# A change to a kernel

A Trainium2 kernel in raw Bass. Each change is traced through the code before it is run; then its result is given, and at the end why.

## The inputs

The reference program's inputs, by name, type and shape:

~~~text
L0_attn_a_x: float32 [2, 1024, 128]
L0_attn_a_Wq: float32 [128, 128]
L0_attn_a_Wk: float32 [128, 128]
L0_attn_a_Wv: float32 [128, 128]
L0_attn_a_Wo: float32 [128, 128]
L0_attn_b_fwd_a_logit: float32 [128]
L0_attn_b_fwd_Wx: float32 [128, 128]
L0_attn_b_fwd_bx: float32 [128]
L0_attn_b_fwd_Wgx: float32 [128, 128]
L0_attn_b_fwd_bgx: float32 [128]
L0_attn_b_fwd_Wga: float32 [128, 128]
L0_attn_b_fwd_bga: float32 [128]
L0_attn_b_fwd_Wo: float32 [128, 128]
L0_attn_b_fwd_bo: float32 [128]
L0_attn_b_bwd_a_logit: float32 [128]
L0_attn_b_bwd_Wx: float32 [128, 128]
L0_attn_b_bwd_bx: float32 [128]
L0_attn_b_bwd_Wgx: float32 [128, 128]
L0_attn_b_bwd_bgx: float32 [128]
L0_attn_b_bwd_Wga: float32 [128, 128]
L0_attn_b_bwd_bga: float32 [128]
L0_attn_b_bwd_Wo: float32 [128, 128]
L0_attn_b_bwd_bo: float32 [128]
L0_attn_b_ld_W: float32 [128, 128]
L0_attn_b_ld_b: float32 [128]
L0_ffn_weight: float32 [128, 128]
L0_ffn_alpha: float32 [1]
L0_ffn_bias: float32 [128]
L1_attn_a_Wq: float32 [128, 128]
L1_attn_a_Wk: float32 [128, 128]
L1_attn_a_Wv: float32 [128, 128]
L1_attn_a_Wo: float32 [128, 128]
L1_attn_a_bo: float32 [128]
L1_attn_b_W_query: float32 [16, 128, 8]
L1_attn_b_W_key: float32 [16, 128, 8]
L1_attn_b_W_val: float32 [16, 128, 8]
L1_attn_b_W_out: float32 [16, 8, 128]
L1_ffn_Wg: float32 [128, 8]
L1_ffn_We: float32 [128, 128]
L1_ffn_be: float32 [128]
~~~

## The kernel

This version passes the check below. Parts that the changes do not touch are left out, as marked.

~~~python
from contextlib import ExitStack
import numpy as np
import concourse.bass as bass
from concourse import mybir
ALU = mybir.AluOpType
ACT = mybir.ActivationFunctionType
AX = mybir.AxisListType
F32 = mybir.dt.float32
BF16 = mybir.dt.bfloat16
F16 = mybir.dt.float16
P = 128
B, S = 2, 1024
N = B * S
NC = N // 512
NT = N // P
H, D = 16, 8
# ... lines 17 to 21 left out
WT = -(-S // QT)
# ... lines 23 to 28 left out
UNITS = B * H
KT = S // P
# ... lines 31 to 45 left out
WG = ((0, 4), (4, 4), (8, 3))
OW = 3 * QT
W_NAMES = ["wq0", "wk0", "wv0", "wo0", "f_x", "f_gx", "f_ga", "f_o", "b_x", "b_gx", "b_ga", "b_o", "ld",
# ... lines 49 to 53 left out
def build(nc, xT, weights, biases, wg, out, stages=8):
    with ExitStack() as ctx:
        def sb(name, shape, dt=F32):
            return ctx.enter_context(nc.sbuf_tensor(name, shape, dt))
        def sem(name):
            return ctx.enter_context(nc.semaphore(name))
        qw_dram = nc.dram_tensor("qw_dram", (4 * D, H, B * QW), BF16).ap()
        kw_dram = nc.dram_tensor("kw_dram", (4 * D, H, B * KW), BF16).ap()
        mw_dram = nc.dram_tensor("mw_dram", (UNITS, 32, P), BF16).ap()
        ow_dram = nc.dram_tensor("ow_dram", (B, H, 32, 4 * OW), F32).ap()
# ... lines 64 to 70 left out
        def bk(i):
            return wide[:, i, :] if i < 6 else bank[i - 6][:, :]
# ... lines 73 to 75 left out
        xp = sb("xp", [P, B, PADW])
        W = sb("W", [P, len(W_NAMES), P])
        bias = sb("bias", [P, len(B_NAMES)])
        wgs = sb("wgs", [P, E])
        ident = sb("ident", [P, P])
        identb = sb("identb", [P, P], BF16)
        ones = sb("ones", [P, P])
# ... lines 83 to 88 stand in the diff
        maskk = sb("maskk", [P, WT, QT], BF16)
        hmask = sb("hmask", [P, H])
        hmaskT = sb("hmaskT", [H, H, D + 1])
        rowsel = sb("rowsel", [P, P])
        mrow = sb("mrow", [P, 512])
        mtmp = sb("mtmp", [P, 512])
# ... lines 95 to 102 left out
        V = sb("V", [P, B * WT, H, D + 1])
        aT = sq
# ... lines 105 to 108 left out
        o = PAIRS * B * KW // 2
# ... lines 110 to 116 left out
        partf = [[blocks(t, 3 * S // 2 * i, S) for i in range(2)] for t in (scr, xcsq)]
# ... lines 118 to 122 left out
        KQs = sb("KQs", [P, PAIRS * B * QW], BF16)
# ... lines 124 to 129 left out
        onesb = sb("onesb", [P // 2, PAIRS * B * KW // 64], BF16)
        sel = sb("sel", [4 * H, 4, P])
        selw = sb("selw", [P, 8, P])
        denw = sb("denw", [P, B, P])
        q0f = sb("q0f", [P, B, 3])
        q0m = sb("q0m", [P, B, 3, H], BF16)
        s0 = [t[0:H, o - KW:o].rearrange("p (t k) -> p t k", t=WT) for t, o in ((scr, 6496), (xcsq, 2 * N))]
        s0s = sb("s0s", [H, B, 4])
        s0t = sb("s0t", [P, B, WT, H])
        o0 = sb("o0", [H, B, H, D + 1])
        o0s = sb("o0s", [H, B, D + 1])
        z0 = sb("z0", [H, B, H, D])
        q0x = sb("q0x", [H, B, 3])
        q0o = sb("q0o", [P, B])
# ... lines 144 to 146 left out
        tall = scr[:, 5 * S:5 * S + 256].rearrange("p (t j) -> p t j", j=32)
        parts = scr[:, 5 * S + 256:5 * S + 384].bitcast(BF16)
        rows = scr[:, 5 * S + 384:5 * S + 512].bitcast(BF16)
        quarter = scr[:, 5 * S + 512:5 * S + 768].bitcast(BF16).rearrange("p (g c) -> p g c", g=4)
        mgb = scr[:, 4 * S:5 * S]
# ... lines 152 to 168 left out
        x_new = sem("x_new")
# ... lines 170 to 184 left out
        ws_ready, ws_exp = sem("ws_ready"), sem("ws_exp")
        wv_done = sem("wv_done")
        w_den, w_in, w_rden = sem("w_den"), sem("w_in"), sem("w_rden")
# ... lines 188 to 196 left out
        pv_done, pv_evac = sem("pv_done"), sem("pv_evac")
# ... lines 198 to 201 left out
        rb_mm = sem("rb_mm")
        g0 = sem("g0")
        g0v = sem("g0v")
        g0a = sem("g0a")
        at_out, o_mm = sem("at_out"), sem("o_mm")
# ... lines 207 to 217 left out
        def w(name):
            return W[:, WI[name], :]
        def bcol(name):
            return bias[:, BI[name]:BI[name] + 1]
        def xch(t, c):
            return t[:, 512 * c:512 * c + 512]
# ... lines 224 to 310 left out
        def _(sp):
            for c in range(NC):
                sp.dma_start(xch(x, c), xT[:, 512 * c:512 * c + 512]).then_inc(x_loaded, 16)
# ... lines 314 to 331 left out
            def windowed_attention():
                def store(b, k):
                    sp.wait_ge(part3, 2 * len(WG) * b + len(WG) * (2 - k))
# ... lines 335 to 353 left out
                def heads_out(u):
                    b, p, r, h = place_w(u)
                    sp.wait_ge(pv_evac, u + 1)
                    sp.dma_start(ow_dram[b, h, :, :].rearrange("r (c q) -> c r q", c=4),
                                 ow[:, u % 4, :]).then_inc(o_out[u % 4], 16)
                def batch_in(b):
# ... lines 360 to 365 stand in the diff
                load_group(0)
                load_group(1)
                sp.wait_ge(win_const, 1)
                for u in range(AHEAD_W - 1):
                    turned(u, mw_dram[u, :, :])
                    if u:
# ... lines 372 to 375 left out
                for u in range(UNITS):
                    if u + AHEAD_W - 1 < UNITS:
                        turned(u + AHEAD_W - 1, mw_dram[u + AHEAD_W - 1, :, :])
                    if u + AHEAD_W - 2 < UNITS:
# ... lines 380 to 388 left out
                heads_out(UNITS - 2)
                heads_out(UNITS - 1)
                batch_in(1)
            def store_full(k, b, j, parts):
                dst = (qf_dram if k else kf_dram)[j * D:j * D + D, :, S * b:S * b + S].rearrange("d h c -> h d c")
                sp.dma_start(dst, parts[k][:, STORED[k][j], :]).then_inc(part_out[k], 16)
            def full_attentions():
                def load_group(g):
                    b, p0 = g // GROUPS, g % GROUPS * 2
                    for odd in range(2):
                        for k, (t, dram) in enumerate(((kop, kf_dram), (qop, qf_dram))):
                            rows_in(t[:, p0:p0 + 2, S * b:S * b + S], 64 * odd, k,
                                    dram[:, 2 * p0 + odd:2 * p0 + 4:2, S * b:S * b + S], op_in[2 * g + odd])
                def shift(i):
                    s, j = UNITS + i, UNITS + i // 2
                    b, y, p, r, h = place(i)
                    sp.wait_ge(nm_out[j % 4], 16 * (j // 4 + 1))
                    at, o = S * b + 512 * y, 8 * (i % 2)
                    sp.dma_start(qop[r + KR:r + KR + 2, p, at:at + 512],
                                 m_dram[i // 2, o:o + 8, :].rearrange("(a c) q -> a (c q)", a=2)).then_inc(nm_in[s % 8], 16)
                def pair(i):
                    turned(UNITS + i // 2, m_dram[i // 2, :, :])
                    shift(i)
                    shift(i + 1)
                def heads_out(i):
                    s = UNITS + i
                    sp.wait_ge(pv_evac, s + 1)
                    sp.dma_start(o_dram[i // H, i % H, :, :, :].rearrange("r c q -> c r q"), of[:, s % 4, :]).then_inc(o_out[s % 4], 16)
                def block_in(blk):
                    for j in range(4):
                        sp.wait_ge(o_out[j], 16 * (UNITS + H * (blk + 1)) // 4)
                    sp.dma_start(denf[:, blk % 4, :], o_dram[blk, :, D, :, :].rearrange("h c q -> c h q")).then_inc(o_den, 16)
                    at = 512 * (blk % 4)
                    sp.dma_start(aT[:, at:at + 512], o_dram[blk, :, 0:D, :, :].rearrange("h r c q -> h r (c q)")).then_inc(o_in[blk % 4], 16)
# ... lines 423 to 425 left out
                def sums_spread(blk):
# ... lines 427 to 430 left out
                    sp.dma_start(xc[:, at:at + 512], d_dram[blk, :, :, :].rearrange("h c q -> h (c q)").unsqueeze(1)
# ... lines 432 to 492 left out
        def _(pool):
# ... lines 494 to 561 left out
            def add_means(t):
                pool.wait_ge(mt_evac, t + 1)
                pool.tensor_tensor(mrow[:, :], mrow[:, :], mtmp[:, :], ALU.add).then_inc(mt_add, 1)
            if nst > 0:
                for u in range(UNITS):
                    pool.wait_ge(wx_read, len(WG) * (u + 1))
                    split_shift(u, nmw[0:QT, u % 4, :], QT, u, 0)
            def recurrent():
                pool.wait_ge(xn_ready, NC * 3)
                for c in range(NC):
                    pool.tensor_tensor(xch(x, c), xch(x, c), xn(c), ALU.add).then_inc(r_sum, 1)
                for n in range(2 * NC):
                    pool.wait_ge(r_decay, n + 1)
                    a = rb[:, 1, 512 * n:512 * n + 512]
                    pool.tensor_tensor(rc[:, 512 * n:512 * n + 512], a, a, ALU.mult).then_inc(r_square, 1)
                for i, (d, c) in enumerate(ORDER):
                    if c >= 2:
# ... lines 579 to 582 left out
                        pool.tensor_tensor(g, g, rc[:, 512 * n:512 * n + 512], ALU.mult).then_inc(r_drive, 1)
            pool.wait_ge(pv_evac, UNITS)
# ... lines 585 to 605 left out
            def chain(r, name):
                if name in ("div0", "div1"):
# ... lines 608 to 610 left out
                    pool.tensor_tensor(xch(aT, c), xch(aT, c), xch(xc, c), ALU.mult).then_inc(c_div, 1)
                if name in ("square1", "square2") and r != LAST:
                    pool.wait_ge(mx_read, m_index[r, "mean" + name[-1]] + 1)
                    for c in RUN_CHUNKS[r]:
                        pool.tensor_tensor(xch(sq, c), xch(xc, c), xch(xc, c), ALU.mult).then_inc(c_square, 1)
# ... lines 616 to 626 left out
                if name == "add" and r != LAST:
                    pool.wait_ge(mx_read, m_index[r, "gate"] + 1)
                    for c in RUN_CHUNKS[r]:
                        pool.tensor_tensor(xch(x, c), xch(x, c), xch(xc, c), ALU.add).then_inc(c_x, 1)
# ... lines 631 to 650 left out
        def _(pe):
            def mm(o, l, r, start=True, stop=True, **kw):
                return nc.tensor.matmul(o, l, r, start=start, stop=stop, **kw)
            def track(c, i, chunk):
                for g in range(4):
                    ins = mm(bk(TRACK)[32 * g:32 * g + 32, P * c:P * c + P], wmean[:, i:i + 1].broadcast_to((P, 32)),
                             chunk[:, P * g:P * g + P])
                if c == NC - 1:
                    ins.then_inc(mt_mm, 1)
            def layernorm(k, tracked, after=None):
                def mean(c):
                    if k == 0:
                        pe.wait_ge(x_loaded, 16 * (c + 1))
                    else:
                        pe.wait_ge(x_new, NC * (k - 1) + c + 1)
# ... lines 666 to 672 left out
                    mm(bk(MEAN[c % 2]), meanw[:, :], xch(x, c)).then_inc(ln_mean, 1)
# ... lines 674 to 707 left out
            def ternary():
                pe.wait_ge(tw, 1)
                pe.wait_ge(pv_evac, 7)
# ... lines 711 to 772 left out
            def zero_values():
                pe.wait_ge(g0v, 4)
# ... lines 775 to 780 left out
            def zero_column():
                pe.wait_ge(g0v, 14)
# ... lines 783 to 786 left out
            def keep_busy(count, o):
                cols = maskk[:, :, :].rearrange("p t k -> p (t k)")[:, 0:512]
                for _ in range(count):
                    mm(o, identb[:, :], cols)
            def windowed_attention():
# ... lines 792 to 812 left out
                def mask_scores(u, g):
# ... lines 814 to 820 left out
                    if n >= 3:
                        pe.wait_ge(ws_exp, n - 2)
                    mm(bk(3 + g)[:, 0:k * QT], identb[:, :], maskk[:, t:t + k, :].rearrange("p t k -> p (t k)"))
                def scores(u, g, y):
# ... lines 825 to 829 left out
                    if y == t + WG[g][1] - 1:
                        ins.then_inc(ws_ready, 1)
                def values(u):
                    b, p, r, h = place_w(u)
                    pe.wait_ge(ws_exp, len(WG) * (u + 1))
                    if u == 0:
                        pe.wait_ge(g0v, 4)
                    if u == 1:
                        pe.wait_ge(g0v, 6)
                    if u == 5:
                        pe.wait_ge(g0v, 15)
# ... lines 841 to 843 left out
                    if u >= 2:
                        pe.wait_ge(pv_evac, u - 1)
# ... lines 846 to 853 left out
                pe.wait_ge(g0v, 1)
                zero_scores(0)
                keep_busy(8, bk(7))
                for u in range(AHEAD_W):
                    for g, (t, k) in enumerate(WG):
# ... lines 859 to 861 left out
                        keep_busy(1, bk(7))
# ... lines 863 to 867 left out
                for u in range(UNITS):
                    ahead = u + AHEAD_W < UNITS
                    if u == 4:
                        zero_column()
                    if u % 6 == 3:
                        pe.wait_ge(pv_evac, u - 1)
                        keep_busy(12, bk(6 + u % 2))
                    for g, (t, k) in enumerate(WG):
# ... lines 876 to 886 left out
                values(UNITS - 1)
            def spread_means():
                pe.wait_ge(xn_ready, NC * 5)
                pe.wait_ge(mt_add, 4)
                for c in range(NC):
                    for g in range(4):
                        ins = mm(bk(g)[:, P * c:P * c + P], rowsel[32 * g:32 * g + 32, :],
                                 mrow[32 * g:32 * g + 32, P * c:P * c + P])
# ... lines 895 to 901 stand in the diff
                    return 2 * (n % 2)
                def score_entry(n):
                    if n >= 3:
                        pe.wait_ge(sc_exp, n - 2)
                    return bk(4 + n % 3)
                def maximum(i, c, half):
# ... lines 908 to 914 left out
                    q0 = S * b + 512 * y + P * c
                    k0 = S * b + 512 * half
# ... lines 917 to 919 left out
                def scores(i, t):
                    b, y, p, r, h = place(i)
                    if t == 0:
                        pe.wait_ge(nm_in[(UNITS + i) % 8], 16 * ((UNITS + i) // 8 + 1))
                    q0, k0 = S * b + 512 * y, S * b + P * t
                    mm(score_entry(s_index[i, t]), kop[r:r + KR + 2, p, k0:k0 + P],
                       qop[r:r + KR + 2, p, q0:q0 + 512]).then_inc(sc_ready, 1)
                def values(i, t):
# ... lines 928 to 930 left out
                    if t == 0:
                        pe.wait_ge(pv_evac, UNITS + i)
# ... lines 933 to 945 left out
                def fill(r, count):
                    if r == LAST:
                        keep_busy(count, bk(7))
                def chain(r, name):
# ... lines 950 to 960 left out
                    if name == "wo":
# ... lines 962 to 964 left out
                        for j, c in enumerate(chunks):
                            if r != LAST:
                                pe.wait_ge(c_div, 4 * (layer - 1) + c + 1)
                            ins = mm(wide[:, k + j, :], w("wo%d" % layer), xch(aT, c))
                    if name in ("mean1", "mean2"):
# ... lines 970 to 972 left out
                        for j, c in enumerate(chunks):
                            if name == "mean2":
                                pe.wait_ge(c_x, summed(r) + j + 1)
                            ins = mm(wide[:, k + j, :], meanw[:, :], xch(x, c))
# ... lines 977 to 984 left out
                    if name == "logits":
                        fill(r, FILL["logits"])
                        pe.wait_ge(mx_read, m_index[r, "norm1"] + 1)
                        for g in range(4):
                            ins = mm(wide[32 * g:32 * g + E, k, 0:32 * tiles], wgs[:, :],
                                     columns(xp[:, b, HALF:HALF + S], t0 % KT, tiles, g))
# ... lines 991 to 1012 left out
                for i in range(AHEAD):
                    for c in range(4):
                        for half in range(2):
                            maximum(i, c, half)
                        keep_busy(2, bk(7))
# ... lines 1018 to 1020 left out
                for tick in range(END):
# ... lines 1022 to 1027 left out
                    if tick == 4 * ALL_SLOTS:
                        for t in range(KT - LAG, KT):
                            values(ALL_SLOTS - 1, t)
                        pe.wait_ge(pv_evac, UNITS + ALL_SLOTS)
                    for r, name in steps_at(tick):
                        chain(r, name)
                    if LAG <= 2 * tick < KT * ALL_SLOTS:
                        for k in (2 * tick - LAG, 2 * tick + 1 - LAG):
                            values(k // KT, k % KT)
# ... lines 1037 to 1056 stand in the diff
                pe.wait_ge(xn_ready, NC * (1 + 2 * k) + c + 1)
                mm(bk(4 + c), tern[:, :], xn(c)).then_inc(f_mm, 1)
                if c == NC - 1:
                    for j in range(NC):
                        track(j, 2, xn(j))
            def recurrent_in(d, c):
# ... lines 1063 to 1067 left out
            def recurrent():
# ... lines 1069 to 1091 left out
                keep_busy(24, bk(7))
                outs(0, 0)
                keep_busy(5, bk(7))
                outs(1, 0)
                keep_busy(4, bk(7))
# ... lines 1097 to 1101 left out
                for c in range(NC):
                    track(c, 1, rb[:, 0, 512 * c:512 * c + 512])
# ... lines 1104 to 1116 left out
                if stage == 4:
                    layernorm(stage, stage)
                    spread_means()
                    project_full(1)
                    full_attentions()
        @block.scalar
# ... lines 1123 to 1128 stand in the diff
                        act.wait_ge(ln_cent, NC * MEANS[k] + c + 1)
                    else:
                        act.wait_ge(x_new, NC * (k - 1) + c + 1)
                    fn(xch(sq, c), xch(x, c), ACT.Square).then_inc(ln_sq, 1)
                def root(c):
                    act.wait_ge(ln_var, NC * k + c + 1)
                    fn(ln_std_s[:, P * c:P * c + P], bk(4 + c % 2)[:, 0:P], ACT.Sqrt, bias=epsc[:, 0:1]).then_inc(ln_std, 1)
                def keep_means():
                    act.wait_ge(mt_mm, tracked + 1)
# ... lines 1138 to 1145 stand in the diff
                    root(1)
                    square(3)
                    keep_means()
                else:
                    keep_means()
                    root(0)
# ... lines 1152 to 1156 left out
            def project_window():
                act.wait_ge(xn_ready, NC)
                for b in range(B):
                    act.copy(xwin[b][:, :, P - 1:P],
                             xp[:, b, HALF:HALF + 1].unsqueeze(1).broadcast_to((P, WT, 1))).then_inc(win_first, 1)
                def second(m, r, o):
                    act.wait_ge(residue, m + 1)
                    fn(o, r, ACT.Copy).then_inc(part2, 1)
                before = None
                m = 0
                for n, (kind, b, _, cols, at) in enumerate(chunks()):
                    src = bk(n % CBUF)[:, 0:cols]
                    act.wait_ge(proj_mm, n + 1)
                    if kind == "v":
                        fn(V[:, at:at + cols // P, :, 0:D], src.rearrange("p (t h d) -> p t h d", h=H, d=D),
                           ACT.Copy).then_inc(part_v, 1)
                    else:
                        k = int(kind == "q")
                        o = (partk, partq)[k][b][:, :, at:at + cols]
                        fn(o[:, 0, :], src, ACT.Copy).then_inc(part1, 1)
# ... lines 1177 to 1182 left out
            def project_full(layer):
                def second(k, c, m):
                    act.wait_ge(fp_res, m + 1)
                    fn(partf[c // 2][k][:, 1, 512 * (c % 2):512 * (c % 2) + 512], res[:, m % 3, :],
                       ACT.Copy).then_inc(fp_second, 1)
                before = None
                for n, (kind, c, m) in enumerate(halves(layer), 3 * NC * (layer - 1)):
                    act.wait_ge(fp_mm, n + 1)
                    src = bk(4 + n % CBUF)
                    if kind == "v":
                        fn(V[:, 4 * c:4 * c + 4, :, 0:D], src.rearrange("p (t h d) -> p t h d", h=H, d=D),
                           ACT.Copy).then_inc(fp_v, 1)
                    else:
                        k = int(kind == "q")
                        fn(partf[c // 2][k][:, 0, 512 * (c % 2):512 * (c % 2) + 512], src,
                           ACT.Copy).then_inc(fp_first, 1)
                    if before:
# ... lines 1200 to 1205 stand in the diff
                    for t in range(0, WT, 5):
                        k = min(5, WT - t)
                        n = min(k * QT, S - t * QT)
                        src = bk(3 + t // 5)[0:H, 0:n]
                        dst = s0[b][:, t:t + k, HALF:HALF + QT] if n == k * QT else s0[b][:, t, HALF:HALF + n]
                        if n == k * QT:
                            src = src.rearrange("p (t k) -> p t k", k=QT)
                        ins = fn(dst, src, ACT.Exp, bias=s0s[:, b, 1:2], scale=SCALE)
                    ins.then_inc(g0a, 1)
            def windowed_attention():
                for k in range(2):
                    act.wait_ge(partw_out[k], 64)
                def weights(u, g):
                    n = len(WG) * u + g
                    t, k = WG[g]
# ... lines 1221 to 1223 left out
                    fn(ptw[:, u % 4, QT * t:QT * (t + k)], bk(3 + g)[:, 0:k * QT], ACT.Exp,
                       scale=SCALE).then_inc(ws_exp, 1)
                def values_out(u):
# ... lines 1227 to 1229 left out
                    fn(ow[:, u % 4, :], bk(6 + u % 2)[:, 0:OW], ACT.Copy).then_inc(pv_evac, 1)
                for u in range(UNITS):
                    for g in range(len(WG)):
# ... lines 1233 to 1235 left out
                values_out(UNITS - 1)
            def full_attentions():
                def weights(i, t):
# ... lines 1239 to 1243 left out
                    fn(ptf[:, n % PTS, :], bk(4 + e % 3), ACT.Exp, scale=SCALE).then_inc(sc_exp, 1)
                def values_out(i):
                    s = UNITS + i
                    act.wait_ge(pv_done, KT * (i + 1))
                    act.wait_ge(o_out[s % 4], 16 * (s // 4))
                    fn(of[:, s % 4, :], bk(7)[:, 0:P], ACT.Copy).then_inc(pv_evac, 1)
                def chain(r, name):
                    chunks = RUN_CHUNKS[r]
                    ts = slice(4 * chunks[0], 4 * chunks[-1] + 4)
                    if name == "square1" and r == LAST:
                        act.wait_ge(mx_read, m_index[r, "mean1"] + 1)
                        for c in chunks:
                            fn(xch(sq, c), xch(xc, c), ACT.Square).then_inc(c_square, 1)
                    if name == "exp":
                        act.wait_ge(mx_read, m_index[r, "logits"] + 1)
                        v = me[:, ts, :]
                        fn(v, v, ACT.Exp).then_inc(c_exp, 1)
                    if name in ("we0", "we1"):
# ... lines 1262 to 1265 left out
                        fn(mgb[:, 512 * j:512 * j + 512], bk(4 + e % 3), ACT.Identity, bias=bcol("be")).then_inc(sc_exp, 1)
                    if name in ("k0", "k1", "q0", "q1"):
# ... lines 1268 to 1271 left out
                        fn(partf[0][k][:, 0, 512 * j:512 * j + 512], wide[:, 2 * (n % 2), :],
# ... lines 1273 to 1289 left out
            def recurrent():
                def states(d, c):
                    act.wait_ge(r_u_mm, NC * d + c + 1)
                    fn(rg[:, 1 + d, 512 * c:512 * c + 512], bk(4 + c), ACT.Identity, bias=bcol("fb"[d] + "_bx")).then_inc(r_u, 1)
# ... lines 1294 to 1299 left out
                for c in range(NC):
                    act.wait_ge(xn_ready, NC * 2 + c + 1)
                    fn(rg[:, 0, 512 * c:512 * c + 512], xn(c), ACT.Gelu_apprx_tanh).then_inc(r_gelu, 1)
                fn(eas[:, 0:1], bcol("f_a"), ACT.Sigmoid).then_inc(ea_ready, 1)
                fn(eas[:, 1:2], bcol("b_a"), ACT.Sigmoid).then_inc(ea_ready, 1)
# ... lines 1305 to 1311 left out
                for d, c in ORDER:
# ... lines 1313 to 1315 left out
                    fn(v, v, ACT.Sqrt, scale=-1.0, bias=ones[:, 0:1]).then_inc(r_root, 1)
# ... lines 1317 to 1334 left out
        def _(dve):
            def tt(o, a, b, op):
                return nc.vector.tensor_tensor(o, a, b, op)
            def layernorm(k):
                def centre(c):
                    dve.wait_ge(ln_mean, NC * MEANS[k] + c + 1)
                    tt(xch(x, c), xch(x, c), bk(MEAN[c % 2]), ALU.subtract).then_inc(ln_cent, 1)
                def rstd(c):
                    dve.wait_ge(ln_std, NC * k + c + 1)
                    nc.vector.reciprocal(ln_rstd_s[:, P * c:P * c + P], ln_std_s[:, P * c:P * c + P]).then_inc(ln_rstd, 1)
                def normalise(c):
                    dve.wait_ge(ln_b, NC * k + c + 1)
                    tt(quarters(xn(c)), quarters(xch(x, c)), wide[:, 0:4, P * c:P * c + P], ALU.mult).then_inc(xn_ready, 1)
# ... lines 1348 to 1353 left out
            def centre_weights():
                for i, name in enumerate(CENTRED + ("tern",)):
# ... lines 1356 to 1358 left out
                    nc.vector.tensor_reduce(wsum[:, i:i + 1], v, AX.X, ALU.add).then_inc(w_sum, 1)
                dve.wait_ge(w_sum, 3)
                nc.vector.tensor_scalar(wmean[:, :], wsum[:, :], 1.0 / P, None, ALU.mult).then_inc(w_scaled, 1)
# ... lines 1362 to 1365 left out
            def centre_biases():
# ... lines 1367 to 1371 left out
                tt(b, b, m, ALU.subtract).then_inc(b_centred, 1)
                dve.wait_ge(b_centred, 1)
                tt(bmean[:, :], bmean[:, :], bk(6)[:, 409:410], ALU.add).then_inc(b_sum, 1)
# ... lines 1375 to 1377 left out
            def ternary():
                dve.wait_ge(tw_sum, 1)
                nc.vector.tensor_scalar(ts_[:, 1:2], bk(6)[:, 400:401], 1.0 / (P * P), 0.7,
                                        ALU.mult, ALU.mult).then_inc(tw, 1)
                dve.wait_ge(tw, 2)
                nc.vector.tensor_scalar(ts_[:, 2:3], ts_[:, 1:2], -1.0, None, ALU.mult).then_inc(tw, 1)
                dve.wait_ge(tw, 3)
                nc.vector.tensor_scalar(tg[:, 0, :], w("tern"), ts_[:, 1:2], bcol("alpha"), ALU.is_gt, ALU.mult)
                nc.vector.tensor_scalar(tg[:, 1, :], w("tern"), ts_[:, 2:3], bcol("alpha"), ALU.is_lt,
                                        ALU.mult).then_inc(tw, 1)
                dve.wait_ge(tw, 4)
                tt(tern[:, :], tg[:, 0, :], tg[:, 1, :], ALU.subtract).then_inc(tw, 1)
            def project_window():
# ... lines 1391 to 1398 left out
                def third(m, r, o, k):
                    dve.wait_ge(part2, m + 1)
                    tt(o[:, 2, :], r, o[:, 1, :], ALU.subtract).then_inc(part3, 1)
                before = None
                m = 0
                for n, (kind, b, _, cols, at) in enumerate(chunks()):
                    if kind == "v" and b == 0 and at == 0:
                        windows(1)
                    if kind != "v":
# ... lines 1408 to 1412 left out
                        tt(r, bk(n % CBUF)[:, 0:cols], o[:, 0, :], ALU.subtract).then_inc(residue, 1)
# ... lines 1414 to 1419 left out
            def project_full(layer):
                def third(k, c, m):
                    dve.wait_ge(fp_second, m + 1)
                    o = partf[c // 2][k][:, :, 512 * (c % 2):512 * (c % 2) + 512]
                    tt(o[:, 2, :], res[:, m % 3, :], o[:, 1, :], ALU.subtract).then_inc(fp_third, 1)
# ... lines 1425 to 1437 left out
            def zero_heads():
# ... lines 1439 to 1447 left out
                ins.then_inc(g0v, 1)
            def zero_maximum(b):
# ... lines 1450 to 1458 left out
                nc.vector.tensor_scalar(s0s[:, b, 1:2], s0s[:, b, 0:1], -SCALE, None, ALU.mult).then_inc(g0v, 1)
            def zero_turned():
                dve.wait_ge(g0, 3)
                nc.vector.tensor_copy(s0t[:, :, :, :].rearrange("p b t h -> p (b t h)"),
                                      bk(6)[:, 0:B * WT * H]).then_inc(g0v, 1)
            def zero_divide():
                dve.wait_ge(g0, 4)
                k = 6
                for b in range(B):
                    tt(o0[:, b, :, :], bk(7)[0:H, 160 * b:160 * b + H * (D + 1)].rearrange("p (h d) -> p h d", h=H),
                       hmaskT[:, :, :], ALU.mult).then_inc(g0v, 1)
                dve.wait_ge(g0v, 6)
                for b in range(B):
                    nc.vector.tensor_reduce(o0s[:, b, :], o0[:, b, :, :].rearrange("p h d -> p d h"), AX.X,
                                            ALU.add).then_inc(g0v, 1)
                    dve.wait_ge(g0v, k + 1)
                    nc.vector.reciprocal(s0s[:, b, 2:3], o0s[:, b, D:D + 1]).then_inc(g0v, 1)
                    dve.wait_ge(g0v, k + 2)
                    nc.vector.tensor_scalar(o0s[:, b, 0:D], o0s[:, b, 0:D], s0s[:, b, 2:3], None,
                                            ALU.mult).then_inc(g0v, 1)
                    dve.wait_ge(g0v, k + 3)
                    tt(z0[:, b, :, :], hmaskT[:, :, 0:D], o0s[:, b, 0:D].unsqueeze(1).broadcast_to((H, H, D)),
                       ALU.mult).then_inc(g0v, 1)
                    k += 4
            def zero_out():
                dve.wait_ge(g0, 5)
                dve.wait_ge(pv_evac, 4)
                nc.vector.tensor_copy(q0o[:, :], bk(7)[:, 400:400 + B]).then_inc(g0v, 1)
# ... lines 1487 to 1491 left out
            def windowed_attention():
                def maximum(u, g):
                    t, k = WG[g]
                    dve.wait_ge(wx_ready, len(WG) * u + g + 1)
# ... lines 1496 to 1498 left out
                def reciprocal(b):
                    dve.wait_ge(w_den, 16 * (b + 1))
                    nc.vector.reciprocal(denw[:, b, :], denw[:, b, :]).then_inc(w_rden, 1)
                zero_maximum(0)
                for u in range(UNITS):
                    for g in range(len(WG)):
# ... lines 1505 to 1517 left out
                        zero_maximum(1)
                    if u == 3:
                        zero_turned()
                    if u == AHEAD_W:
                        zero_divide()
# ... lines 1523 to 1529 stand in the diff
                for c in range(NC):
                    v = quarters(xch(x, c))
                    nc.vector.scalar_tensor_tensor(v, wide[:, 0:4, P * c:P * c + P], bmean[:, 0:1], v, ALU.add,
                                                   ALU.add).then_inc(x_out, 1)
            def full_attentions():
# ... lines 1535 to 1546 left out
                def reciprocal(blk):
                    dve.wait_ge(o_den, 16 * (blk + 1))
                    v = denf[:, blk % 4, :]
                    if blk < 4:
                        d(nc.vector.tensor_scalar(v, v, DEN_EPS, None, ALU.add))
                    nc.vector.reciprocal(rdenf[:, blk % 4, :], v).then_inc(o_rden, 1)
                def chain(r, name):
# ... lines 1554 to 1573 left out
                    def wide8(t):
                        return t.unsqueeze(2).broadcast_to((P, tiles, E))
                    shifted, hot = me[:, ts, :], mw[:, ts, :]
                    onehot = moh[:, E * t0:E * (t0 + tiles)].rearrange("p (t e) -> p t e", e=E)
                    if name == "sel":
                        for c in chunks:
                            dve.wait_ge(o_in[c], 16 * layer)
                        tt(aT[:, span], aT[:, span], both, ALU.mult).then_inc(mx_read, 1)
                    if name == "wo":
                        if layer == 1:
                            nc.vector.scalar_tensor_tensor(x[:, span], both, bcol("bo"), x[:, span], ALU.add,
                                                           ALU.add).then_inc(mx_read, 1)
                        else:
                            tt(x[:, span], both, x[:, span], ALU.add).then_inc(mx_read, 1)
                    if name in ("mean1", "mean2"):
                        tt(xc[:, span], x[:, span], both, ALU.subtract).then_inc(mx_read, 1)
                    if name in ("var1", "var2"):
                        d(nc.vector.transpose(turned(tiles), wide[:, k, 0:32 * tiles]))
                        nc.vector.tensor_scalar(lns[:, 0, ts], tall[:, 0:tiles, 0], LN_EPS, None, ALU.add).then_inc(mx_read, 1)
                    if name in ("norm1", "norm2"):
                        at = HALF + P * (t0 % KT)
                        tt(by_group(xp[:, b, at:at + P * tiles]), by_group(xc[:, span]), grouped(both),
                           ALU.mult).then_inc(mx_read, 1)
                    if name == "logits":
# ... lines 1598 to 1600 left out
                        tt(shifted, logits, wide8(small(0)), ALU.subtract)
                        tt(hot, logits, wide8(small(0)), ALU.is_equal).then_inc(mx_read, 1)
                    if name == "onehot":
                        dve.wait_ge(mx_read, m_index[r, "logits"] + 1)
                        d(tt(hot, hot, rank[:, ts, :], ALU.mult))
                        d(nc.vector.tensor_reduce(small(4), hot, AX.X, ALU.max))
                        tt(onehot, hot, wide8(small(4)), ALU.is_equal).then_inc(c_onehot, 1)
                    if name == "total":
                        dve.wait_ge(c_exp, r + 1)
                        d(nc.vector.tensor_reduce(small(1), shifted, AX.X, ALU.add))
                        d(nc.vector.reciprocal(small(3), small(1)))
                    if name == "count":
# ... lines 1613 to 1615 left out
                        d(nc.vector.tensor_tensor_scan(mt2[:, :, :].rearrange("p e t -> p (e t)"),
                                                       keep[:, :, :].rearrange("p e t -> p (e t)"),
                                                       mt1[:, :, :].rearrange("p e t -> p (e t)"), 0.0, ALU.mult, ALU.add))
                        d(tt(mt2[:, :, ts], mt2[:, :, ts], mt1[:, :, ts], ALU.subtract))
                        tt(mloc[:, ts, :], before, mt2[:, :, ts].rearrange("p e t -> p t e"), ALU.add).then_inc(mx_read, 1)
                        dve.wait_ge(mx_read, n + 1)
                        d(nc.vector.scalar_tensor_tensor(mloc[:, ts, :], mloc[:, ts, :], float(CAP), onehot, ALU.is_le,
                                                         ALU.mult))
                        d(nc.vector.tensor_reduce(small(5), mloc[:, ts, :], AX.X, ALU.add))
                        tt(mgate[:, ts], small(5), small(3), ALU.mult).then_inc(c_gate, 1)
                    if name == "gate":
                        dve.wait_ge(sc_exp, s_index[r, "we%d" % (len(chunks) - 1)] + 1)
                        v = mgb[:, 0:P * tiles]
                        tt(by_group(xc[:, span]), grouped(both), by_group(v), ALU.mult).then_inc(mx_read, 1)
                    if name == "add" and r == LAST:
                        dve.wait_ge(mx_read, m_index[r, "gate"] + 1)
                        tt(x[:, span], x[:, span], xc[:, span], ALU.add).then_inc(c_x, 1)
                    if name in ("k0", "k1", "q0", "q1"):
# ... lines 1634 to 1638 left out
                        tt(res[:, m % 3, :], wide[:, k, :], partf[0][q][:, 0, 512 * j:512 * j + 512],
                           ALU.subtract).then_inc(mx_read, 1)
                for i in range(AHEAD):
                    for c in range(4):
                        maximum(i, c)
                        if c == 0 and i and i % 2 == 0:
                            turn(UNITS + i // 2 - 1, UNITS + i - 1)
                for tick in range(END):
                    i, c = tick // 4 + AHEAD, tick % 4
                    if i < ALL_SLOTS:
                        maximum(i, c)
                        if c == 0 and i % 2 == 0:
                            turn(UNITS + i // 2 - 1, UNITS + i - 1)
                    if i == ALL_SLOTS and c == 0:
                        turn(UNITS + i // 2 - 1, UNITS + i - 1)
                    if c == 3 and tick // 4 % H == 2 and H < tick // 4 < ALL_SLOTS:
                        reciprocal(tick // 4 // H - 1)
                    if tick == 4 * ALL_SLOTS:
                        reciprocal(7)
# ... lines 1658 to 1674 stand in the diff
                    nc.vector.scalar_tensor_tensor(xch(x, c), bk(4 + c), bcol("ffn_b"), xch(x, c), ALU.add,
                                                   ALU.add).then_inc(x_new, 1)
            def recurrent():
                tt(eas[:, 2:3], bcol("f_bo"), bcol("b_bo"), ALU.add).then_inc(r_bias, 1)
                dve.wait_ge(r_bias, 1)
                nc.vector.tensor_scalar(eas[:, 3:4], eas[:, 2:3], 0.5, None, ALU.mult).then_inc(r_bias, 1)
                dve.wait_ge(ea_ready, 2)
                for d in range(2):
                    for c in range(NC):
# ... lines 1684 to 1687 left out
                        nc.vector.tensor_scalar(a, a, eas[:, d:d + 1], None, ALU.mult).then_inc(r_decay, 1)
                        g = rb[:, 0, at:at + 512]
                        tt(g, g, rg[:, 1 + d, 512 * c:512 * c + 512], ALU.mult).then_inc(r_in, 1)
                def scan(d, b):
                    at = N * d + S * b
                    a, g, h = rb[:, 1, at:at + S], rb[:, 0, at:at + S], rg[:, 1 + d, S * b:S * b + S]
                    if d:
                        a, g, h = a[:, ::-1], g[:, ::-1], h[:, ::-1]
                    nc.vector.tensor_tensor_scan(h, a, g, 0.0, ALU.mult, ALU.add).then_inc(r_scan, 1)
                dve.wait_ge(r_decay, 2 * NC)
                dve.wait_ge(r_in, 2 * NC)
                for i, (d, c) in enumerate(ORDER[0:NC]):
# ... lines 1700 to 1702 left out
                    tt(g, g, rc[:, at:at + 512], ALU.mult).then_inc(r_in, 1)
# ... lines 1704 to 1709 left out
                for c in range(NC):
                    dve.wait_ge(r_out_mm, c + 1)
                    nc.vector.scalar_tensor_tensor(rg[:, 0, 512 * c:512 * c + 512], bk(c), 0.5, xn(c), ALU.mult,
                                                   ALU.add).then_inc(r_y, 1)
                for c in range(NC):
                    dve.wait_ge(r_ld_mm, c + 1)
                    dve.wait_ge(r_sum, c + 1)
                    nc.vector.scalar_tensor_tensor(xch(x, c), bk(4 + c), bcol("ld_b"), xch(x, c), ALU.add,
                                                   ALU.add).then_inc(x_new, 1)
# ... lines 1719 to 1750 left out
    bs.update(ld_b=a["L0_attn_b_ld_b"], ffn_b=a["L0_ffn_bias"], bo=a["L1_attn_a_bo"], be=a["L1_ffn_be"],
              alpha=np.repeat(a["L0_ffn_alpha"], P))
# ... lines 1753 to 1764 left out
~~~

## The check

Each version is built for the chip and then run in the instruction-level simulator with its race detector on. The run must end, and the outputs must be finite and agree with the reference within bounds. A version can fail by a data race, a semaphore race, a deadlock, NaN or inf, wrong values, a read of memory that it has not written, or a refusal by the build. The simulator fills memory that was never written with NaN and refuses most reads of bytes that still belong to an earlier tile.

## Change 1, to the kernel above

~~~diff
--- before.py
+++ after.py
@@ -83,6 +83,7 @@
         meanw = sb("meanw", [P, P])
         tri = sb("tri", [P, P])
         epsc = sb("epsc", [P, 1])
+        tabled = sb("tabled", [P, 1])
         keep = sb("keep", [P, E, NT])
         rank = sb("rank", [P, NT, E])
         maskq = sb("maskq", [P, WT, P], BF16)
@@ -360,6 +361,8 @@
                     for j in range(4):
                         sp.wait_ge(o_out[j], 16 * H * (b + 1) // 4)
                     sp.dma_start(denw[:, b, :], ow_dram[b, :, D, 0:S].rearrange("h (g q) -> h g q", g=8)).then_inc(w_den, 16)
+                    if b:
+                        sp.wait_ge(at_out, 2)
                     sp.dma_start(aT[:, S * b:S * b + S], ow_dram[b, :, 0:D, 0:S]).then_inc(w_in, 16)
                 for k in (1, 0):
                     store(0, k)
@@ -895,7 +898,7 @@
                 ins.then_inc(mt_spread, 1)
             def full_attentions():
                 pe.wait_ge(x_out, NC)
-                keep_busy(40, bk(7))
+                keep_busy(48, bk(7))
                 def entry(n):
                     if n >= 2:
                         pe.wait_ge(mx_read, n - 1)
@@ -1037,20 +1040,23 @@
             def project_out_window():
                 pe.wait_ge(wx_read, len(WG) * UNITS)
                 pe.wait_ge(moe_const, 1)
-                for c in range(NC):
-                    pe.wait_ge(w_rden, c // 2 + 1)
-                    if c == 3:
-                        pe.wait_ge(ws_exp, len(WG) * UNITS)
-                    for j in range(4):
-                        ins = mm(bk(c)[:, j * P:j * P + P], selw[:, 4 * (c % 2) + j, :], denw[:, c // 2, :])
-                    ins.then_inc(rb_mm, 1)
-                pe.wait_ge(pv_evac, UNITS)
-                pe.wait_ge(g0v, 16)
+                pe.wait_ge(ws_exp, len(WG) * UNITS)
                 pe.wait_ge(w_centred, 3)
-                for c in range(NC):
-                    pe.wait_ge(at_out, c + 1)
-                    track(c, 0, xch(aT, c))
-                    mm(bk(4 + c), w("wo0"), xch(aT, c)).then_inc(o_mm, 1)
+                for b in range(B):
+                    pe.wait_ge(w_rden, b + 1)
+                    for c in (2 * b, 2 * b + 1):
+                        for j in range(4):
+                            ins = mm(bk(c)[:, j * P:j * P + P], selw[:, 4 * (c % 2) + j, :], denw[:, c // 2, :])
+                        ins.then_inc(rb_mm, 1)
+                    pe.wait_ge(g0v, 16 + b)
+                    if b:
+                        pe.wait_ge(pv_evac, UNITS)
+                    for c in (2 * b, 2 * b + 1):
+                        pe.wait_ge(at_out, c + 1)
+                        track(c, 0, xch(aT, c))
+                        mm(bk(4 + c), w("wo0"), xch(aT, c)).then_inc(o_mm, 1)
+                    if b == 0:
+                        keep_busy(6, bk(3))
             def ffn(k, c):
                 if c == 0:
                     pe.wait_ge(tw, 5)
@@ -1123,6 +1129,8 @@
         def _(act):
             def fn(o, i, f, **kw):
                 return nc.scalar.activation(o, i, f, **kw)
+            def table(f):
+                fn(tabled[:, 0:1], epsc[:, 0:1], f)
             def layernorm(k, tracked):
                 def square(c):
                     if k in MEANS:
@@ -1138,8 +1146,12 @@
                     if tracked >= 2:
                         act.wait_ge(mt_add, tracked - 1)
                     fn(mtmp[:, :] if tracked else mrow[:, :], bk(TRACK), ACT.Copy).then_inc(mt_evac, 1)
+                if k < 3:
+                    table(ACT.Sqrt)
                 square(0)
                 square(1)
+                if k == 3:
+                    table(ACT.Sqrt)
                 if k in MEANS:
                     root(0)
                     square(2)
@@ -1200,6 +1212,7 @@
                         second(*before)
                     before = (k, c, m) if kind != "v" else None
             def query_zero():
+                table(ACT.Exp)
                 act.wait_ge(q0_const, 2)
                 for b in range(B):
                     act.wait_ge(g0v, 2 + b)
@@ -1523,7 +1536,6 @@
                     if u == H + 10:
                         reciprocal(0)
                 turn(UNITS - 1, UNITS - 1)
-                reciprocal(1)
             def true_x():
                 dve.wait_ge(mt_spread, 1)
                 dve.wait_ge(b_sum, 1)
@@ -1658,17 +1670,20 @@
                     for r, name in steps_at(tick):
                         chain(r, name)
             def add_projection():
-                for c in range(NC):
-                    dve.wait_ge(w_in, 16 * (c // 2 + 1))
-                    dve.wait_ge(rb_mm, c + 1)
-                    tt(xch(aT, c), xch(aT, c), bk(c), ALU.mult).then_inc(at_out, 1)
-                    if c == 2:
-                        dve.wait_ge(at_out, 3)
-                        nc.vector.tensor_copy(aT.rearrange("p (b s) -> p b s", b=B)[:, :, 0:1],
-                                              q0o[:, :].unsqueeze(2)).then_inc(g0v, 1)
-                for c in range(NC):
-                    dve.wait_ge(o_mm, c + 1)
-                    tt(xch(x, c), bk(4 + c), xch(x, c), ALU.add).then_inc(x_new, 1)
+                for b in range(B):
+                    if b:
+                        dve.wait_ge(w_den, 16 * (b + 1))
+                        nc.vector.reciprocal(denw[:, b, :], denw[:, b, :]).then_inc(w_rden, 1)
+                    for c in (2 * b, 2 * b + 1):
+                        dve.wait_ge(w_in, 16 * (b + 1))
+                        dve.wait_ge(rb_mm, c + 1)
+                        tt(xch(aT, c), xch(aT, c), bk(c), ALU.mult).then_inc(at_out, 1)
+                        if c == 2 * b:
+                            dve.wait_ge(at_out, c + 1)
+                            nc.vector.tensor_copy(aT[:, S * b:S * b + 1], q0o[:, b:b + 1]).then_inc(g0v, 1)
+                    for c in (2 * b, 2 * b + 1):
+                        dve.wait_ge(o_mm, c + 1)
+                        tt(xch(x, c), bk(4 + c), xch(x, c), ALU.add).then_inc(x_new, 1)
             def ffn(k):
                 for c in range(NC):
                     dve.wait_ge(f_mm, NC * k + c + 1)
~~~

### Trace

1. Hunks in order.
   - New SBUF tensor `tabled` [P, 1] fp32.
   - SP `batch_in(1)` waits `at_out >= 2` between the `denw` load and the `aT` load.
   - PE `full_attentions` start: `keep_busy` 40 to 48 on bank 7.
   - PE `project_out_window`: split by batch `b`; banks 0–3 (`rb_mm`), 4–7 (`o_mm`), `TRACK`; waits `ws_exp`, `w_centred`, `w_rden`, `g0v` 16 + b, and `pv_evac` only for b = 1; six filler matmuls into bank 3.
   - ACT `table(f)`: reads `epsc`, writes `tabled`, no increment; called in `layernorm` for k < 3 before `square(0)`, for k = 3 after `square(1)`, and in `query_zero`.
   - DVE `windowed_attention` loses `reciprocal(1)`.
   - DVE `add_projection`: split by batch, takes over the `denw` reciprocal, two one-column `q0o` copies instead of one.

2. Space and shapes. `tabled` adds 4 bytes per partition before padding, which is small growth. `q0o[:, b:b + 1]` is [P, 1] and `aT[:, S * b:S * b + 1]` is [P, 1]; both lie in SBUF and the copy is a legal VectorE form. The ACT operands are [P, 1] SBUF fp32.

3. Does the new SP wait close a cycle? SP issues the `denw` load for b = 1 (`w_den` 32) before it waits. `at_out` 2 needs DVE chunks 0 and 1, which need `w_in >= 16` (the b = 0 load, issued earlier) and `rb_mm` 1, 2. Those need PE's `wx_read`, `moe_const`, `ws_exp`, `w_centred` and `w_rden >= 1`. `reciprocal(0)` still runs at `u == H + 10`. None of the printed producers needs the b = 1 `aT` load, so there is no cycle here.

4. PE and DVE trip by trip.
   - b = 0: PE writes banks 0 and 1, `rb_mm` = 2, then waits `g0v >= 16`. DVE multiplies chunk 0 (`at_out` 1), waits for it, copies column 0 (`g0v` 16), multiplies chunk 1 (`at_out` 2), then waits `o_mm` 1. PE passes, projects chunks 0 and 1 into banks 4 and 5, and issues the filler. DVE adds into `x` (`x_new` 1, 2).
   - b = 1: DVE waits `w_den >= 32` and inverts (`w_rden` 2). PE, waiting on `w_rden >= 2`, writes banks 2 and 3 (`rb_mm` 4), then waits `g0v >= 17`. DVE waits `w_in >= 32`, multiplies chunk 2 (`at_out` 3), copies column S (`g0v` 17), multiplies chunk 3 (`at_out` 4).
   - PE projects into 6 and 7; DVE adds (`x_new` 4). Every count is reached.

5. Is 16 the right base for `g0v`? `zero_heads` gives 1, two `zero_maximum` give 3, `zero_turned` 4, two products 6, two batches of four 14, `zero_out` 15. PE's waits 4, 6, 14 and 15 agree. The two new copies are 16 and 17, and all printed increments are on DVE, in order.

6. Can a DMA semaphore be met by the wrong increments? The Trainium skill's DMA page warns that two DMAs in flight on one semaphore can satisfy a wait between them. For `w_in >= 16`, the second load now starts only after `at_out` 2, hence after that wait has passed. For `w_den >= 16`, the second load needs all `o_out`, hence unit 31's exponentials. Those follow DVE maxima issued after `reciprocal(0)`. The b = 1 waits ask for the full 32. These are sound.

7. PSUM banks of the early b = 0 half. Banks 3, 4, 5 carried scores (`bk(3 + g)`), read by ACT with `ws_exp`; PE now waits for all of `len(WG) * UNITS` first. Banks 6 and 7 carry values until `pv_evac`; only chunks 2 and 3 write them, behind `pv_evac >= UNITS`. Banks 0 to 2 are reached only after `wx_read`. The filler in bank 3 precedes chunk 3's `rb` on the same engine; that matmul starts afresh, and no reader exists between.

8. Could `track` for b = 0 hit bank 6 or 7 before evacuation? The value of `TRACK` is left out. The removed loop bounds it: with banks 4–7, a projection into `bk(4 + c)` with `start=True` would replace tracked columns before `mt_mm`. With 1–3, `track(0)` after only `at_out` 1 would damage an unread `rb` bank. Only bank 0 suits the passing version. In the new order bank 0 is tracked after `at_out` 1, and `rb` for chunks 2 and 3 goes to banks 2 and 3, so the tracked columns survive. The PSUM page says a starting matmul clears bits, not data, so the four disjoint column pieces stay.

9. `aT = sq`: can ACT's next squares overwrite `aT` early? Where `square(c)` waits on `x_new`, `x_new` c + 1 follows `o_mm` c + 1, and `track` on that chunk precedes that matmul on PE, whose matmuls complete in order. For the b = 1 load, chunks 2 and 3 are written only after `at_out` 2, and squares of them need `x_new` 3 and 4. No overlap arises.

10. Moved waits. The old `ws_exp` wait for chunk 3 is now earlier and covers all banks. `w_centred >= 3` moves ahead of `rb`; the old `o_mm` also needed it before `add_projection` could end, so its producer cannot stand behind that function. `values(UNITS - 1)` precedes on PE, so `pv_evac` UNITS needs nothing later on PE.

11. `tabled` and `epsc`. `tabled` is never read. Its writes are on one strict-FIFO engine with many increment/wait pairs between calls. Who writes `epsc` before `table(ACT.Sqrt)` at k = 0? The old first read, `root(0)`, stood behind `ln_var`. The new one stands at the head of `layernorm(0)` with no wait inside it. Neither the write of `epsc` nor ACT's main sequence before `layernorm(0)` (lines 1317 to 1334) is printed. An initial constant wait there would close this; its absence would make an unordered read. The printed lines do not establish a failure. Later calls (k >= 1, `query_zero`) follow a `root(0)` that already read `epsc`.

12. Numbers. `Sqrt` and `Exp` of a small constant affect nothing downstream. The divisor, the column replacement and the projection keep their old formulas, only in batch order: column 0 gets `q0o[:, 0]`, column S gets `q0o[:, 1]`, each before its projection. The 48 fillers overwrite bank 7 as the 40 did, after the same `x_out` wait.

13. Weighing. The batch split closes on counts, banks and aliases. Its riskiest new access is the b = 0 projection into banks 4 and 5 before all values are evacuated, closed by `pe.wait_ge(ws_exp, len(WG) * UNITS)`. The remaining exposure is the first read of `epsc`, which would be unordered if no unseen wait covers it. The forecast is a pass, with that reservation.

Verdict before the run: it passes the check (chance of passing: 64 in 100).

### Result

The version passed the check.

## Why change 1 passed

A near version failed with a semaphore race:

~~~text
SemaphoreRace: SP (I-360) increments semaphore 163:w_in from 16 to 32 and is not ordered after DVE (I-18801)'s wait for it >= 16, which can be met by SP (I-292) (incremented it to 16) and also by this update: on hardware the wait may pass after either.
~~~

From that version to this one:

~~~diff
--- before.py
+++ after.py
@@ -362,4 +362,6 @@
                         sp.wait_ge(o_out[j], 16 * H * (b + 1) // 4)
                     sp.dma_start(denw[:, b, :], ow_dram[b, :, D, 0:S].rearrange("h (g q) -> h g q", g=8)).then_inc(w_den, 16)
+                    if b:
+                        sp.wait_ge(at_out, 2)
                     sp.dma_start(aT[:, S * b:S * b + S], ow_dram[b, :, 0:D, 0:S]).then_inc(w_in, 16)
                 for k in (1, 0):
~~~

The weakest place is `w_in`, which both batches share. In `batch_in(1)`, `if b: sp.wait_ge(at_out, 2)` stands before the second `aT` load. DVE reaches `at_out` 2 only after both batch-0 passes of `dve.wait_ge(w_in, 16 * (b + 1))`, so the increment to 32 cannot meet a wait for 16. The near version differs only in lacking that wait. Its message says that SP I-360 raises `w_in` from 16 to 32 unordered after DVE I-18801's wait for 16, which either update could meet.

That rule comes from the message. The Trainium skill's DMA page gives the chip's reason: two DMAs in flight on one semaphore can fill the count before the first has landed.

The kernel before the change had these loads without the extra wait. Why it passed is not settled by the printed lines. In `reciprocal(1)` DVE waited for `w_den` 32, from a DMA queued behind the first `aT` load, before any `w_in` wait. That pass settles nothing about the chip. This change moves the reciprocal behind the batch-0 waits.

No cycle results: `at_out` 2 needs only batch-0 loads and `rb_mm` 2, and PE computes batch 0 before waiting for `w_rden` 2.

The trace in hindsight. Step 6 decided it: `at_out` 2 follows the batch-0 `w_in` waits. Step 13 nevertheless ranked the writes to banks 4 and 5 as riskiest.

Step 8 is false in "after only `at_out` 1" and "Only bank 0 suits the passing version". The old PE code waited for `g0v` 16 before any `track`; with 15 earlier increments, the 16th came after `at_out` 3. Banks 0, 1 and 2 had been read by then, so the old code excluded only bank 3 of the first four. In the new order, bank 1 could still be unread at `track(0)`, and bank 2 would be overwritten by chunk 2's `rb`. The pass makes bank 0 likely; the value is left out. The step's "before `mt_mm`" is also false for bank 7: in the old loop `track(3)` raises `mt_mm` before the projection into `bk(7)`, so what speaks against bank 7 is that no printed wait orders that projection after ACT's copy of `bk(TRACK)`.

Step 11 rested on left-out lines; the pass settles its doubt for the checker only.

To carry over. When a wait on another semaphore is moved behind a wait on a DMA semaphore shared by two loads, check that the second load is held until the consumer has passed its wait for the first count, or is otherwise ordered after the first load's increment.
